# A change to a kernel

A Trainium2 kernel in raw Bass. Each change is traced through the code before it is run; then its result is given, and at the end why.

## The inputs

From the reference program:

~~~python
kernel_name = 'mk_seq_preln_d1_jaxref_r4_a655c6'
~~~

The reference program's inputs, by name, type and shape:

~~~text
L0_attn_x: float32 [4, 512, 512]
L0_attn_Wq: float32 [512, 512]
L0_attn_bq: float32 [512]
L0_attn_Wk: float32 [512, 512]
L0_attn_bk: float32 [512]
L0_attn_Wv: float32 [512, 512]
L0_attn_bv: float32 [512]
L0_attn_Wbeta: float32 [512, 4]
L0_attn_bbeta: float32 [4]
L0_attn_Walpha: float32 [512, 4]
L0_attn_balpha: float32 [4]
L0_ffn_gate_W_packed: int32 [4096, 256]
L0_ffn_gate_scales: float32 [4096, 16]
L0_ffn_up_W_packed: int32 [4096, 256]
L0_ffn_up_scales: float32 [4096, 16]
L0_ffn_down_W_packed: int32 [512, 2048]
L0_ffn_down_scales: float32 [512, 128]
~~~

## The kernel

This version passes the check below. Parts that the changes do not touch are left out, as marked.

~~~python
from contextlib import ExitStack
import concourse.bass as bass
from concourse import mybir
F32 = mybir.dt.float32
F16 = mybir.dt.float16
I32 = mybir.dt.int32
ALU = mybir.AluOpType
ACT = mybir.ActivationFunctionType
NT = 16
NG = 8
NI = NG * 16
XS = 2.0 ** 9
QS = 2.0 ** 10
WS = 2.0 ** 8
IS = 2.0 ** -2
LS = 2.0 ** 8
CODE = WS * 2.0 ** 14
GK = 0.7978845608028654
CUB = 0.044715
class Waits:
    def __init__(self, eng):
        self.eng, self.seen = eng, {}
    def wait_ge(self, sem, value):
        if self.seen.get(sem.name, 0) < value:
            self.eng.wait_ge(sem, value)
            self.seen[sem.name] = value
class Banks:
    def __init__(self, ring):
        self.ring, self.turn, self.freed = ring, 0, {bank: [] for bank in range(8)}
    def take(self, pe, *free):
        bank = self.ring[self.turn % len(self.ring)]
        self.turn += 1
        for sem, value in self.freed[bank]:
            pe.wait_ge(sem, value)
        self.freed[bank] = free
        return bank
KQ = [(kind, h) for h in range(4) for kind in "kq"]
QKV_EARLY = ([(kind, 0, h) for kind in "kq" for h in range(4)] + [("v", 0, h) for h in range(3)]
             + [("k", 1, 0)])
QKV_FIRST = [("k", 1, 2), ("q", 1, 2), ("k", 1, 3), ("q", 1, 3)]
XP = [(0, 0), (1, 0), (0, 1)]
WORDER = {1: 0, 0: 4, 2: 8}
LA, BETA, CD, TD, W2B = 0, 5, 6, 7, 8
GS = 1.0 / (XS * WS)
G0 = 0
def fills(T):
    b, c = T // 4, T % 4
    out = [QKV_FIRST[c]] if b == 0 else []
    if b in (1, 2):
        out += [(kind, b + 1, h) for kind, h in KQ[2 * c:2 * c + 2]]
    if T + 3 < NT:
        out.append(("v", (T + 3) // 4, (T + 3) % 4))
    return out
def nth(i):
    return i + 1 if i < 32 else (i ^ 1) + 1
def on_pool(i):
    return 8 <= i < 15 and i != 11 or 32 <= i < NI - 2
ILO = {}
for _i in sorted(range(NI), key=nth):
    ILO[_i] = 1 + sum(on_pool(j) == on_pool(_i) for j in ILO)
PRODUCT = {name: n + 1 for n, name in enumerate(("P1", "P5", "P7", "P6", "P4", "P3", "P2"))}
COMBINED = {name: n + 1 for n, name in enumerate(("U2", "U3", "odd", "ends", "even"))}
def pair_base(kind, m, each):
    return each * (2 * (m - 16) + (kind == "up"))
def whi_count(k, nib):
    if k < 12:
        return 2 * k + nib + 1
    g, c = k // 6 - 2, k % 6
    return 24 + 10 * g + (1, 2 + nib, 4, 5 + nib, 7 + nib, 9 + nib)[c]
def wlo_count(k, nib):
    if k < 12:
        return 2 * k + nib + 1
    g, c = k // 6 - 2, k % 6
    return 24 + 6 * g + {0: 1, 2: 2, 4: 3 + nib, 5: 5 + nib}[c]
def pair_count(k):
    return 2 * (k // 6 - 2) + k % 6 // 2 + 1
def block_kernel(nc, x, wqkv, bqk, bv, wab, bab, codes, scales, out):
    with ExitStack() as ctx:
        def sb(name, shape, dt):
            return ctx.enter_context(nc.sbuf_tensor(name, shape, dt))
        def sem(name):
            return ctx.enter_context(nc.semaphore(name))
        X1 = sb("X1", [128, NT, 512], F32)
        XT = sb("XT", [128, 2, 4, NT * 128], F16)
        WR0 = sb("WR0", [128, 2, 12, 512], F16)
        WR1 = sb("WR1", [128, 2, 12, 512], F16)
        REG = sb("REG", [128, 2, 2, 2048], F32)
        vv = sb("vv", [128, 4, 512], F32)
        load = sb("load", [128, 4, 512], I32)
        tb = sb("tb", [128, 512], I32)
        wf = sb("wf", [128, 2, 512], F32)
        fw = sb("fw", [128, 2, 512], F32)
# ... lines 93 to 95 left out
        wab_f = sb("wab_f", [128, 4, 8], F32)
        wab_h = sb("wab_h", [128, 2, 4, 8], F16)
        bst = sb("bst", [128, 2, 6], F32)
        mv = sb("mv", [128, 2, 2], F32)
        rs = sb("rs", [128, 2, 2], F32)
        half = sb("half", [128, 4], F32)
        kn_s = sb("kn_s", [128, 2, 5, 4], F32)
        bigA = sb("bigA", [128, 3072], F32)
        bigB = sb("bigB", [128, 2048], F32)
        bigC = sb("bigC", [128, 1024], F32)
        bigD = sb("bigD", [128, 1280], F32)
        def two(ap):
            return ap.rearrange("p (s n) -> p s n", s=2)
        st, xh = two(bigA[:, 0:1024]), two(bigA[:, 1024:2048])
        lau = bigA[:, 2048:3072].bitcast(F16).rearrange("p (s a n) -> p s a n", s=2, a=2)
        dec, att, kwb = two(bigB[:, 0:1024]), bigB[:, 1024:1536], bigB[:, 1536:2048]
        ident, upper, lower, ones = (bigC[:, 128 * j:128 * j + 128] for j in range(4))
        bvb = bigC[:, 512:1024]
        junk = bigD[:, 0:256].bitcast(mybir.dt.bfloat16)
        sm = bigD[:, 256:832].rearrange("p (a n) -> p a n", a=9)
        z = bigD[:, 832:960].rearrange("p (t g) -> p t g", g=8)
        la_h = two(bigD[:, 960:1024].bitcast(F16))
        lau_t, lower_h = bigD[:, 1024:1088], bigD[:, 1088:1152].bitcast(F16)
        WRX = bigA[:, :].bitcast(F16).rearrange("p (g a s k n) -> p g a s k n", g=2, a=2, s=3, k=2)
        R = [two(bigB[:, 512 * j:512 * j + 512]) for j in range(4)]
        GX = [two(bigD[:, 0:512].bitcast(F16)), two(bigD[:, 512:1024].bitcast(F16))]
        GX = [[two(half_set[:, a, :]) for a in range(2)] for half_set in GX]
        GX.append([two(bigB[:, 256:512].bitcast(F16)), two(bigD[:, 1024:1280].bitcast(F16))])
        raw, scl = [load[:, j, :] for j in (0, 2)], [load[:, j, :].bitcast(F32) for j in (1, 3)]
        vals = {"gate": two(load[:, 2:4, :].rearrange("p a n -> p (a n)").bitcast(F32)), "up": two(bigB[:, 1024:2048])}
        def wide(kind, g, a, j):
            if kind == "up":
                return WRX[:, g % 2, a, j]
            return XT[:, a, 0:2, 512 * j + 256:512 * j + 512] if g % 2 else GX[j][a]
        s5b, tS = bigB[:, 0:256], bigB[:, 512:1024]
        wf2 = two(bigC[:, :])
        TB = [REG[:, b % 2, b // 2, :].bitcast(F16).rearrange("p (a t k n) -> p a t k n", a=2, t=4, k=2)
              for b in range(4)]
        WR = [WR0, WR1]
# ... lines 135 to 141 left out
        PS = [ctx.enter_context(nc.psum_tensor(f"ps{i}", [128, 512], F32)) for i in range(8)]
        def h4(ap):
            return ap.rearrange("p (h t) -> p h t", h=4)
        def tiles(ap, odd):
            return ap.rearrange("p k (u e n) -> p k u e n", u=2, e=2)[:, :, :, odd, :]
        def flat4(ap):
            return ap.rearrange("p (k u n) -> p k u n", k=2, u=2)
        def small4(i, T):
            return sm[:, i, 4 * T:4 * T + 4]
        def slot(i):
            n, j = i // 4, i % 4
            return ihl_r[:, j] if n >= 3 and n % 2 else ihl_s[:, j]
        def pair(i):
            return (PS[2], PS[3]) if i < 12 or i % 2 else (PS[4], PS[5])
        def half_bank(kind, name):
            first = 2 if kind == "gate" else 0
            j, o = {"P1": (first, 0), "P5": (first + 1, 0), "P7": (4, 0), "P6": (5, 0), "P4": (first + 1, 0),
                    "P3": (first, 256), "P2": (first, 0)}[name]
            return PS[j][:, o:o + 256]
        def place(k):
            return k % 2 if k < 12 else 0
        def loaded(k):
            return 32 * (k // 2 + 1 if k < 12 else k - 5)
        u16 = tb[:, :].bitcast(F16)
        s_x = [sem(f"s_in{b}") for b in range(7)]
        s_w = [sem(f"s_w{j}") for j in range(3)]
        s_const, s_out = sem("s_const"), sem("s_out")
        s_chunk = [sem(f"s_chunk{k}") for k in range(2)]
        s_setup = sem("s_setup")
        s_stat = {tag: sem(f"s_stat_{tag}") for tag in ("n1", "n2")}
        s_rstd = {tag: sem(f"s_rstd_{tag}") for tag in ("n1", "n2")}
        s_xh = {tag: sem(f"s_xh_{tag}") for tag in ("n1", "n2")}
        s_turn = {tag: sem(f"s_turn_{tag}") for tag in ("n1", "n2")}
        s_hi = {tag: sem(f"s_hi_{tag}") for tag in ("n1", "n2")}
        s_lo = {tag: sem(f"s_lo_{tag}") for tag in ("n1", "n2")}
        s_logit, s_wabh, s_wab, s_wqh, s_wql = (sem(n) for n in ("s_logit", "s_wabh", "s_wab", "s_wqh", "s_wql"))
        s_mm = {kind: sem(f"s_mm_{kind}") for kind in "qkv"}
        s_qkv = {kind: sem(f"s_{kind}") for kind in "qkv"}
        s_gatev, s_gatea, s_gatep, s_cum = (sem(n) for n in ("s_gatev", "s_gatea", "s_gatep", "s_cum"))
        s_lau, s_D, s_dec, s_mask, s_decw = (sem(n) for n in ("s_lau", "s_D", "s_dec", "s_mask", "s_decw"))
        s_kn, s_S, s_ss, s_kscale = (sem(n) for n in ("s_kn", "s_S", "s_ss", "s_kscale"))
        s_kw, s_attn, s_dl, s_yl, s_yg = (sem(n) for n in ("s_kw", "s_attn", "s_dl", "s_yl", "s_yg"))
        s_state, s_yla, s_x1 = (sem(n) for n in ("s_state", "s_yla", "s_x1"))
        s_gu = {kind: sem(f"s_mm_{kind}") for kind in ("gate", "up")}
        s_sq, s_pp, s_tanh, s_wg, s_inter = (sem(n) for n in ("s_sq", "s_pp", "s_tanh", "s_wg", "s_inter"))
        s_gelu = sem("s_gelu")
        s_ihi, s_ilov, s_ilop, s_dn, s_ev = (sem(n) for n in ("s_ihi", "s_ilov", "s_ilop", "s_dn", "s_ev"))
        s_dq, s_whi, s_wlo, s_wl1 = (sem(n) for n in ("s_dq", "s_whi", "s_wlo", "s_wl1"))
        s_chain, s_shi, s_wsum = (sem(n) for n in ("s_chain", "s_shi", "s_wsum"))
        s_R, s_T, s_thi, s_tlo = (sem(n) for n in ("s_R", "s_T", "s_thi", "s_tlo"))
        s_prod, s_snap, s_comb = sem("s_prod"), sem("s_snap"), sem("s_comb")
        def ilo(i):
            return (s_ilop if on_pool(i) else s_ilov), ILO[i]
        def x1(T):
            return (s_x1, 3 * (T // 4) + T % 4) if T % 4 else (s_yla, T + 1)
        bank_of = {}
# ... lines 198 to 200 left out
        def _(eng):
# ... lines 202 to 215 left out
            def logits(T):
                pe.wait_ge(s_hi["n1"], T + 1)
                pe.wait_ge(s_lo["n1"], T + 1)
                pe.wait_ge(s_wab, 1)
                n = 0
                for kt in range(4):
                    for xp, wp in XP:
                        mm = eng.matmul(PS[4][:, 8 * T:8 * T + 8], XT[:, xp, kt, 128 * T:128 * T + 128],
                                        wab_h[:, wp, kt, :], start=(n == 0), stop=(n == 11))
                        n += 1
                mm.then_inc(s_logit, 1)
            def qkv(kind, b, h):
                pe.wait_ge(s_hi["n1"], 4 * b + 4)
                pe.wait_ge(s_lo["n1"], 4 * b + 4)
                j, done = "qkv".index(kind), 4 * b + h + 1
                bank = bank_of[kind, b, h] = banks.take(pe, (s_qkv[kind], done))
                n = 0
                for kt in range(4):
                    pe.wait_ge(s_wqh, WORDER[j] + kt + 1)
                    pe.wait_ge(s_wql, WORDER[j] + kt + 1)
                    for xp, wp in XP:
                        xs = XT[:, xp, kt, 512 * b:512 * b + 512]
                        if kind == "v":
                            lhs, rhs = xs[:, 128 * h:128 * h + 128], wq[:, wp, kt, 1024:1536]
                        else:
                            o = 512 * j + 128 * h
                            lhs, rhs = wq[:, wp, kt, o:o + 128], xs
                        mm = eng.matmul(PS[bank][:, :], lhs, rhs, start=(n == 0), stop=(n == 11))
                        n += 1
                mm.then_inc(s_mm[kind], 1)
            def gates_sum():
                pe.wait_ge(s_gatea, 3)
                pe.wait_ge(s_gatev, 1)
                pe.wait_ge(s_setup, 6)
                for i, m in enumerate((upper, ones, lower)):
                    mm = eng.matmul(PS[4][:, 64 * i:64 * i + 64], m[:, :], sm[:, 0, :], start=True, stop=True)
                mm.then_inc(s_cum, 1)
            def decay(T):
                s = T % 2
                bank = bank_of["dec", T] = banks.take(pe, (s_dec, T + 1))
                pe.wait_ge(s_setup, 7)
                pe.wait_ge(s_lau, T + 1)
                eng.matmul(PS[bank][:, :], lower_h[:, :], lau[:, s, 0, :], start=True, stop=False)
                eng.matmul(PS[bank][:, :], lower_h[:, :], lau[:, s, 1, :], start=False, stop=True).then_inc(s_D, 1)
            def head(T):
                b, c = T // 4, T % 4
                pe.wait_ge(s_qkv["q"], 4 * b + 4)
                pe.wait_ge(s_qkv["k"], 4 * b + 4)
                free = [(s_ss, T + 1)] + ([(s_kw, 3 * b + c + 1)] if c < 3 else [])
                kn = bank_of["kn", T] = banks.take(pe, *free)
                for h in range(4):
                    t = eng.transpose(PS[kn][:, 128 * h:128 * h + 128],
                                      kT[:, b % 2, h, 128 * c:128 * c + 128], ident[:, :])
                t.then_inc(s_kn, 1)
                if T >= 1:
                    pe.wait_ge(s_attn, T)
                else:
                    pe.wait_ge(s_gatea, 6)
                for h in range(4):
                    mm = eng.matmul(PS[4][:, 128 * h:128 * h + 128], kT[:, b % 2, h, 128 * c:128 * c + 128],
                                    qT[:, b % 2, h, 128 * c:128 * c + 128], start=True, stop=True)
                mm.then_inc(s_S, 1)
            def mid(T):
                b, c = T // 4, T % 4
                pe.wait_ge(s_qkv["v"], T + 1)
                if c < 3:
                    dl = bank_of["dl", T] = banks.take(pe, (s_state, 3 * b + c + 1))
                    pe.wait_ge(s_kw, 3 * b + c + 1)
                    for h in range(4):
                        mm = eng.matmul(PS[dl][:, 128 * h:128 * h + 128], kwb[:, 128 * h:128 * h + 128],
                                        vv[:, c, 128 * h:128 * h + 128], start=True, stop=True)
                    mm.then_inc(s_dl, 1)
                yl = bank_of["yl", T] = banks.take(pe, (s_yla, T + 1))
                pe.wait_ge(s_attn, T + 1)
                for h in range(4):
                    mm = eng.matmul(PS[yl][:, 128 * h:128 * h + 128], att[:, 128 * h:128 * h + 128],
                                    vv[:, c, 128 * h:128 * h + 128], start=True, stop=True)
                mm.then_inc(s_yl, 1)
                if c >= 1:
                    yg = bank_of["yg", T] = banks.take(pe, (s_x1, 3 * b + c))
                    pe.wait_ge(s_state, 3 * b + c)
                    for h in range(4):
                        mm = eng.matmul(PS[yg][:, 128 * h:128 * h + 128], qT[:, b % 2, h, 128 * c:128 * c + 128],
                                        st[:, (T - 1) % 2, 128 * h:128 * h + 128], start=True, stop=True)
                    mm.then_inc(s_yg, 1)
            def weights(k, nib):
                pe.wait_ge(s_whi, whi_count(k, nib))
                if k >= 12 and k % 6 in (1, 3):
                    pe.wait_ge(s_wsum, pair_count(k))
                else:
                    pe.wait_ge(s_wlo, wlo_count(k, nib))
            def upgate(i):
# ... lines 308 to 322 left out
                for o, bank, kind in ((0, pg, "gate"), (4, pu, "up")):
# ... lines 324 to 327 left out
                    for kt in range(4):
                        for xp, wp in XP:
                            mm = eng.matmul(bank[:, :], buf[:, wp, o + kt, 128 * j:128 * j + 128],
                                            XT[:, xp, kt, 512 * b:512 * b + 512], start=(n == 0), stop=(n == 11))
                            n += 1
                    mm.then_inc(s_gu[kind], 1)
            def products(kind, m):
                g, b, u = m // 8, m % 8 // 2, m % 2
# ... lines 336 to 348 left out
                def comb(j):
                    return lambda wp, kt: wide(kind, g, wp, j)[:, kt, 128 * u:128 * u + 128]
                def left(k, o):
                    return lambda wp, kt: buf[:, wp, base + k + kt, o:o + 128]
                def toks(k, o):
                    return lambda xp, kt: XT[:, xp, k + kt, t0 + o:t0 + o + 256]
                def sums(t):
                    return lambda xp, kt: TB[b][:, xp, t, kt, :]
                def product(name, w, x):
                    n = 0
                    for kt in range(2):
                        for xp, wp in XP:
                            mm = eng.matmul(half_bank(kind, name), w(wp, kt), x(xp, kt), start=(n == 0), stop=(n == 5))
                            n += 1
                    mm.then_inc(s_prod, 1)
                product("P1", left(0, e0), toks(0, 0))
                product("P5", left(0, o0), sums(0))
# ... lines 366 to 375 left out
            def down(n, tt):
# ... lines 377 to 380 left out
                for j in range(4):
# ... lines 382 to 384 left out
                    for ip, wp in ((0, 0), (0, 1), (1, 0)):
                        mm = eng.matmul(PS[bank][:, :], ih[:, ip, 128 * tt:128 * tt + 128], buf[:, wp, 8 + j, :],
                                        start=(m == 0), stop=(m == 11))
                        m += 1
                mm.then_inc(s_dn, 1)
            for T in range(4):
                turn("n1", T)
            for T in range(4, NT):
                qkv(*QKV_EARLY[T - 4])
                turn("n1", T)
                logits(T - 4)
            qkv("q", 1, 0)
            for T in range(NT - 4, NT):
                logits(T)
            qkv("k", 1, 1)
            gates_sum()
            qkv("q", 1, 1)
            decay(0)
            for T in range(NT):
                i, fill = T - 4, fills(T)
                head(T)
                if T + 1 < NT:
                    decay(T + 1)
                for f in fill[:2]:
                    qkv(*f)
                if not fill:
                    upgate(i)
                if T >= 1:
                    turn("n2", T - 1)
                for f in fill[2:]:
                    qkv(*f)
                if i > 0 and i % 4 == 0:
                    for tt in range(4):
                        down(i // 4 - 1, tt)
                if i >= 0 and fill:
                    upgate(i)
                mid(T)
            for tt in range(3):
# ... lines 423 to 440 left out
        def _(eng):
            ac = Waits(eng)
            def turn(tag, T):
                ac.wait_ge(s_turn[tag], T + 1)
                eng.copy(XT[:, 0, :, 128 * T:128 * T + 128], h4(PS[bank_of[tag, T]][:, :])).then_inc(s_hi[tag], 1)
            def weights_high(j, ks):
                ac.wait_ge(s_w[j], 16)
                for k in ks:
                    eng.mul(wq[:, 0, k, 512 * j:512 * j + 512], wsrc[j][:, k, :], QS).then_inc(s_wqh, 1)
            def project(kind, b, h):
                if kind == "q":
                    ac.wait_ge(s_const, 64)
                    ac.wait_ge(s_mm["q"], 4 * b + h + 1)
                    eng.activation(qT[:, b % 2, h, :], PS[bank_of["q", b, h]][:, :], ACT.Identity,
                                   bias=bqk_s[:, h:h + 1], scale=1.0 / (XS * QS)).then_inc(s_qkv["q"], 1)
            def gates():
                ac.wait_ge(s_gatev, 3)
                eng.activation(sm[:, 0, :], sm[:, 0, :], ACT.Exp).then_inc(s_gatea, 1)
                eng.activation(sm[:, 1, :], sm[:, 1, :], ACT.Exp).then_inc(s_gatea, 1)
                ac.wait_ge(s_gatev, 8)
                eng.activation(sm[:, 0, :], sm[:, 0, :], ACT.Ln).then_inc(s_gatea, 1)
                eng.activation(sm[:, 2, :], sm[:, 2, :], ACT.Ln).then_inc(s_gatea, 1)
                ac.wait_ge(s_gatea, 3)
                eng.mul(la_h[:, 0, :], sm[:, 0, :], LS).then_inc(s_gatea, 1)
                ac.wait_ge(s_cum, 1)
                eng.activation(sm[:, 6:9, :], PS[4][:, 0:192].rearrange("p (a n) -> p a n", a=3),
                               ACT.Exp).then_inc(s_gatea, 1)
            def decay(T):
                ac.wait_ge(s_D, T + 1)
                if T >= 2:
                    ac.wait_ge(s_attn, T - 1)
                eng.activation(dec[:, T % 2, :], PS[bank_of["dec", T]][:, :], ACT.Exp,
                               scale=1.0 / LS).then_inc(s_dec, 1)
            def norms_of_k(T):
                s, kn = T % 2, PS[bank_of["kn", T]]
                ac.wait_ge(s_kn, T + 1)
                if T >= 1:
                    ac.wait_ge(s_ss, T)
                if T >= 2:
                    ac.wait_ge(s_kscale, 4 * (T - 2) + 2)
                for h in range(4):
                    sq = eng.activation(junk[:, 128 * h:128 * h + 128], kn[:, 128 * h:128 * h + 128], ACT.Square,
                                        accum_out=kn_s[:, s, 0, h:h + 1])
                sq.then_inc(s_ss, 1)
            def square(i, pg):
                if i >= 2:
                    ac.wait_ge(*ilo(i - 2))
                eng.activation(fw[:, i % 2, :], pg, ACT.Square, scale=CUB ** 0.5 * GS).then_inc(s_sq, 1)
            def tanh(i):
                w = fw[:, i % 2, :]
                ac.wait_ge(s_pp, nth(i))
                eng.activation(w, w, ACT.Tanh, scale=GK * GS).then_inc(s_tanh, 1)
            def gelu(i, pg):
                if i >= 2:
                    ac.wait_ge(*ilo(i - 2))
                eng.activation(fw[:, i % 2, :], pg, ACT.Gelu_apprx_tanh, scale=GS).then_inc(s_gelu, 1)
            def inter_high(i):
                n = i // 4
                ac.wait_ge(s_inter, nth(i))
                before = n - 1 if n < 3 else (2 if n == 4 else (n - 2 if n > 4 else -1))
                if before >= 0:
                    ac.wait_ge(s_dn, 4 * before + 4)
                if n == 3:
                    ac.wait_ge(s_yl, NT)
                eng.copy(slot(i)[:, 0, :], fw[:, i % 2, :]).then_inc(s_ihi, 1)
            def act_tile(i):
                pg = pair(i)[0][:, :]
                ac.wait_ge(s_gu["gate"], i + 1)
                if i < G0:
                    square(i, pg)
                    tanh(i)
                else:
                    gelu(i, pg)
                inter_high(i)
            def dq_mul(k):
                g, buf = k // 6, WR[k // 6 % 2]
                for nib in range(2):
                    ac.wait_ge(s_dq, 6 * k + 5 + nib)
                    if g == 0:
                        ac.wait_ge(s_wql, 12)
                    if g == 1:
                        ac.wait_ge(s_mm["v"], 16)
                    if g >= 2:
                        ac.wait_ge(s_dn, 16 * (g - 1))
                    eng.copy(buf[:, 0, 2 * (k % 6) + nib, :], wf[:, nib, :]).then_inc(s_whi, 1)
            def dq_first(k):
                base, buf = k % 6 * 2, WR[k // 6 % 2]
                ac.wait_ge(s_dq, 6 * k + 6)
                ac.wait_ge(s_dn, 16 * (k // 6 - 1))
                eng.copy(tiles(buf[:, 0, base:base + 2, :], 0), tiles(wf[:, :, :], 0)).then_inc(s_whi, 1)
            def dq_second(k):
                base, buf = k % 6 * 2, WR[k // 6 % 2]
                for nib in range(2):
                    ac.wait_ge(s_dq, 6 * k + 5 + nib)
                    eng.copy(buf[:, 0, base + nib, :], wf2[:, nib, :]).then_inc(s_whi, 1)
            def dequant(k):
                if k >= 12 and k % 6 < 4:
                    (dq_second if k % 2 else dq_first)(k)
                else:
                    dq_mul(k)
            def dq_sums(k):
                g, base = k // 6, k % 6 // 2 * 4
                kind = "up" if base else "gate"
                a11, a21, a12 = tiles(wf[:, :, :], 0), tiles(wf[:, :, :], 1), tiles(wf2, 0)
                def high(j):
                    return wide(kind, g, 0, j).rearrange("p k (u n) -> p k u n", u=2)
                ac.wait_ge(s_chain, 4 * pair_count(k))
                for src, hi in ((a21, tiles(WR[g % 2][:, 0, base:base + 2, :], 1)), (a11, high(0)),
                                (flat4(tS), high(1)), (a12, high(2))):
                    eng.copy(hi, src).then_inc(s_shi, 1)
            def token_sums(b):
                ac.wait_ge(s_T, 4 * b + 4)
                ac.wait_ge(s_yg, 12)
                for t, q in enumerate((0, 3, 1, 2)):
                    eng.copy(TB[b][:, 0, t], R[q]).then_inc(s_thi, 1)
# ... lines 556 to 640 left out
        def _(eng):
            dv = Waits(eng)
            def stats(tag, T):
                s = T % 2
                if tag == "n1":
                    dv.wait_ge(s_x[(0, 4, 5, 6)[T] if T < 4 else T // 4], 16)
                else:
                    dv.wait_ge(*x1(T))
                eng.bn_stats(bst[:, s, :], X1[:, T, :]).then_inc(s_stat[tag], 1)
                dv.wait_ge(s_stat[tag], 2 * T + 1)
                eng.bn_aggr(mv[:, s, :], bst[:, s, :]).then_inc(s_stat[tag], 1)
            def apply(tag, T):
                s = T % 2
                dv.wait_ge(s_rstd[tag], 2 * T + 2)
                if T >= 2:
                    dv.wait_ge(s_turn[tag], T - 1)
                elif tag == "n2":
                    dv.wait_ge(s_turn["n1"], NT - 1 + T)
                eng.tensor_scalar(xh[:, s, :], X1[:, T, :], mv[:, s, 0:1], rs[:, s, 1:2], ALU.subtract,
                                  ALU.mult).then_inc(s_xh[tag], 1)
            def turn_low(tag, T):
                hi, lo = (XT[:, a, :, 128 * T:128 * T + 128] for a in range(2))
                dv.wait_ge(s_hi[tag], T + 1)
                eng.tensor_tensor(lo, h4(PS[bank_of[tag, T]][:, :]), hi, ALU.subtract).then_inc(s_lo[tag], 1)
            def weights_low(j, ks):
                dv.wait_ge(s_w[j], 16)
                for k in ks:
                    hi, lo = (wq[:, a, k, 512 * j:512 * j + 512] for a in range(2))
                    dv.wait_ge(s_wqh, WORDER[j] + k + 1)
                    eng.scalar_tensor_tensor(lo, wsrc[j][:, k, :], QS, hi, ALU.mult, ALU.subtract).then_inc(s_wql, 1)
            def project(kind, b, h):
                f, done = 1.0 / (XS * QS), 4 * b + h + 1
# ... lines 673 to 679 left out
                elif kind == "k":
                    dv.wait_ge(s_const, 64)
                    dv.wait_ge(s_mm["k"], done)
                    eng.tensor_scalar(kT[:, b % 2, h, :], PS[bank_of["k", b, h]][:, :], f, bqk_s[:, 4 + h:5 + h],
                                      ALU.mult, ALU.add).then_inc(s_qkv["k"], 1)
            def S(i):
                return sm[:, i, :].rearrange("p (t h) -> p t h", h=4)
            def gates():
                za, zb = z[:, :, 0:4], z[:, :, 4:8]
                dv.wait_ge(s_logit, NT)
                eng.scalar_tensor_tensor(
                    z[:, :, :], PS[4][:, 0:128].rearrange("p (t g) -> p t g", g=8), 1.0 / (XS * QS),
                    babb[:, :].unsqueeze(1).broadcast_to([128, NT, 8]), ALU.mult, ALU.add).then_inc(s_gatev, 1)
                dv.wait_ge(s_gatev, 1)
                eng.tensor_scalar(S(0), za, -1.0, 80.0, ALU.mult, ALU.min).then_inc(s_gatev, 1)
                eng.scalar_tensor_tensor(S(1), zb, -1.0, zb, ALU.mult, ALU.min).then_inc(s_gatev, 1)
                dv.wait_ge(s_gatea, 2)
                eng.tensor_scalar(sm[:, 0, :], sm[:, 0, :], 1.0, None, ALU.add).then_inc(s_gatev, 1)
                eng.tensor_scalar(sm[:, 2, :], sm[:, 1, :], 1.0, None, ALU.add).then_inc(s_gatev, 1)
                dv.wait_ge(s_gatev, 5)
                eng.reciprocal(sm[:, 0, :], sm[:, 0, :]).then_inc(s_gatev, 1)
                eng.tensor_scalar(sm[:, 3, :], sm[:, 2, :], -1.0, None, ALU.add).then_inc(s_gatev, 1)
                dv.wait_ge(s_gatev, 7)
                eng.tensor_scalar(sm[:, 0, :], sm[:, 0, :], 1e-6, None, ALU.add).then_inc(s_gatev, 1)
                eng.tensor_scalar(sm[:, 4, :], sm[:, 3, :], 0.0, None, ALU.is_equal).then_inc(s_gatev, 1)
                eng.tensor_scalar(sm[:, 3, :], sm[:, 3, :], 1e-9, None, ALU.max).then_inc(s_gatev, 1)
                dv.wait_ge(s_gatev, 10)
                eng.reciprocal(sm[:, 3, :], sm[:, 3, :]).then_inc(s_gatev, 1)
                dv.wait_ge(s_gatea, 4)
                dv.wait_ge(s_gatev, 11)
                eng.tensor_tensor(sm[:, 2, :], sm[:, 2, :], sm[:, 3, :], ALU.mult).then_inc(s_gatev, 1)
                dv.wait_ge(s_gatev, 12)
                eng.tensor_tensor(sm[:, 2, :], sm[:, 2, :], sm[:, 4, :], ALU.add).then_inc(s_gatev, 1)
                dv.wait_ge(s_gatev, 13)
                eng.tensor_tensor(sm[:, 2, :], sm[:, 2, :], sm[:, 1, :], ALU.mult).then_inc(s_gatev, 1)
                dv.wait_ge(s_gatev, 14)
                eng.scalar_tensor_tensor(S(5), zb, 0.0, S(2), ALU.max, ALU.add).then_inc(s_gatev, 1)
                dv.wait_ge(s_gatea, 6)
                dv.wait_ge(s_gatev, 15)
                eng.tensor_tensor(sm[:, 8, :], sm[:, 8, :], sm[:, 5, :], ALU.mult).then_inc(s_gatev, 1)
            def weigh(T):
                b, c, s = T // 4, T % 4, T % 2
                if c < 3:
                    dv.wait_ge(s_kn, T + 1)
                    dv.wait_ge(s_kscale, 4 * T + 3)
                    dv.wait_ge(s_ss, T + 1)
                    if T >= 1:
                        dv.wait_ge(s_dl, 3 * b + c)
                    eng.tensor_tensor(h4(kwb[:, :]), h4(PS[bank_of["kn", T]][:, :]),
                                      kn_s[:, s, 4, :].unsqueeze(2).broadcast_to([128, 4, 128]),
                                      ALU.mult).then_inc(s_kw, 1)
                dv.wait_ge(s_S, T + 1)
                dv.wait_ge(s_decw, T + 1)
                if T >= 1:
                    dv.wait_ge(s_yl, T)
                eng.tensor_tensor(att[:, :], PS[4][:, :], dec[:, s, :], ALU.mult).then_inc(s_attn, 1)
            def mid(T):
                b, c, s = T // 4, T % 4, T % 2
                if c < 3:
# ... lines 739 to 744 left out
                    else:
# ... lines 746 to 748 left out
                        for h in range(4):
                            hs = slice(128 * h, 128 * h + 128)
                            last = eng.scalar_tensor_tensor(
                                st[:, s, hs], st[:, 1 - s, hs], sm[:, TD, 4 * T + h:4 * T + h + 1], dl[:, hs],
                                ALU.mult, ALU.add)
                        last.then_inc(s_state, 1)
                dv.wait_ge(s_yl, T + 1)
                eng.tensor_tensor(X1[:, T, :], X1[:, T, :], PS[bank_of["yl", T]][:, :], ALU.add).then_inc(s_yla, 1)
                dv.wait_ge(s_yla, T + 1)
                if c >= 1:
                    yg = PS[bank_of["yg", T]]
                    dv.wait_ge(s_yg, 3 * b + c)
                    for h in range(4):
                        hs = slice(128 * h, 128 * h + 128)
                        last = eng.scalar_tensor_tensor(
                            X1[:, T, hs], yg[:, hs], sm[:, CD, 4 * T + h:4 * T + h + 1], X1[:, T, hs],
                            ALU.mult, ALU.add)
                    last.then_inc(s_x1, 1)
                stats("n2", T)
            def gelu_in(i, pg):
                w = fw[:, i % 2, :]
                dv.wait_ge(s_sq, nth(i))
                eng.scalar_tensor_tensor(w, w, 1.0, pg, ALU.add, ALU.mult).then_inc(s_pp, 1)
            def gelu_out(i, pg):
                w = fw[:, i % 2, :]
                dv.wait_ge(s_tanh, nth(i))
                eng.scalar_tensor_tensor(w, w, 1.0, pg, ALU.add, ALU.mult).then_inc(s_wg, 1)
                dv.wait_ge(s_wg, nth(i))
            def inter(i, pu):
                w, f = fw[:, i % 2, :], (0.5 * GS * GS if i < G0 else GS) * IS
                if i >= G0:
                    dv.wait_ge(s_gelu, nth(i) - G0)
                eng.scalar_tensor_tensor(w, w, f, pu, ALU.mult, ALU.mult).then_inc(s_inter, 1)
            def inter_low(i):
                if not on_pool(i):
                    ih = slot(i)
                    dv.wait_ge(s_ihi, nth(i))
                    eng.tensor_tensor(ih[:, 1, :], fw[:, i % 2, :], ih[:, 0, :], ALU.subtract).then_inc(s_ilov, 1)
            def act_tile(i):
                pg, pu = pair(i)
                if i < G0:
                    gelu_in(i, pg[:, :])
                    gelu_out(i, pg[:, :])
                dv.wait_ge(s_gu["up"], i + 1)
                inter(i, pu[:, :])
                inter_low(i)
            def gather(n, tt):
                T = 4 * (n % 4) + tt
                dv.wait_ge(s_dn, 4 * n + tt + 1)
                eng.scalar_tensor_tensor(X1[:, T, :], PS[bank_of["dn", n, tt]][:, :], 1.0 / (WS * IS), X1[:, T, :],
                                         ALU.mult, ALU.add).then_inc(s_ev, 1)
            def dq_bits(k):
                s = place(k)
                dv.wait_ge(s_chunk[s], loaded(k))
                eng.scalar_tensor_tensor(raw[s], raw[s], 12, raw[s], ALU.logical_shift_left,
                                         ALU.bitwise_or).then_inc(s_dq, 1)
                dv.wait_ge(s_dq, 6 * k + 1)
                eng.tensor_scalar(tb[:, :], raw[s], 9, 0x0E000E00, ALU.logical_shift_left,
                                  ALU.bitwise_and).then_inc(s_dq, 1)
                eng.tensor_scalar(raw[s], raw[s], 12, -0x7FFF8000, ALU.logical_shift_left,
                                  ALU.bitwise_and).then_inc(s_dq, 1)
                dv.wait_ge(s_dq, 6 * k + 3)
                eng.tensor_tensor(tb[:, :], tb[:, :], raw[s], ALU.bitwise_or).then_inc(s_dq, 1)
            def dq_finish(k):
# ... lines 813 to 824 left out
                for nib in range(2):
# ... lines 826 to 830 left out
                    eng.scalar_tensor_tensor(dst[:, nib, :], u16[:, nib::2], CODE, scl[s], ALU.mult,
                                             ALU.mult).then_inc(s_dq, 1)
            def token_sums(b):
                dv.wait_ge(s_R, 4 * b + 4)
                for n, (out, x, y) in enumerate(((0, 1, 0), (1, 3, 1), (3, 3, 0), (2, 2, 3))):
                    if n:
                        dv.wait_ge(s_T, 4 * b + n)
                    eng.tensor_tensor(R[out], R[x], R[y], ALU.subtract).then_inc(s_T, 1)
            def combine(kind, m):
                v, at = vals[kind], pair_base(kind, m, 5)
# ... lines 841 to 872 left out
            eng.scalar_tensor_tensor(wab_h[:, 1, :, :], wab_f[:, :, :], QS, wab_h[:, 0, :, :], ALU.mult,
                                     ALU.subtract).then_inc(s_wab, 1)
            stats("n1", 4)
            for T in range(4, NT):
# ... lines 877 to 972 left out
        def _(eng):
            pl = Waits(eng)
            def norm_scale(tag, T):
                s = T % 2
                pl.wait_ge(s_stat[tag], 2 * T + 2)
                eng.tensor_scalar(rs[:, s, 0:1], mv[:, s, 1:2], 1e-5, XS ** -2, ALU.add,
                                  ALU.mult).then_inc(s_rstd[tag], 1)
                pl.wait_ge(s_rstd[tag], 2 * T + 1)
                eng.tensor_tensor(rs[:, s, 1:2], rs[:, s, 0:1], half[:, 0:1], ALU.pow).then_inc(s_rstd[tag], 1)
            def gates():
                pl.wait_ge(s_gatea, 5)
                eng.tensor_scalar(lau_t[:, :], sm[:, 0, :], LS, None, ALU.mult).then_inc(s_gatep, 1)
                pl.wait_ge(s_gatep, 1)
                eng.tensor_tensor(la_h[:, 1, :], lau_t[:, :], la_h[:, 0, :], ALU.subtract).then_inc(s_gatep, 1)
            def decay_rows(T):
                pl.wait_ge(s_gatep, 2)
                pl.wait_ge(s_setup, 5)
                if T >= 2:
                    pl.wait_ge(s_D, T - 1)
                for p in range(2):
                    last = eng.tensor_tensor(
                        h4(lau[:, T % 2, p, :]), upper[:, :].unsqueeze(1).broadcast_to([128, 4, 128]),
                        la_h[:, p, 4 * T:4 * T + 4].unsqueeze(2).broadcast_to([128, 4, 128]), ALU.mult)
                last.then_inc(s_lau, 1)
            def decay_mask(T):
                s = T % 2
                pl.wait_ge(s_dec, T + 1)
                eng.affine_select(out=h4(dec[:, s, :]), in_=h4(dec[:, s, :]), compare_op=ALU.is_ge, fill=0.0,
                                  base=0, pattern=[[0, 4], [1, 128]], channel_multiplier=-1).then_inc(s_mask, 1)
            def head(T):
                b, c, s = T // 4, T % 4, T % 2
                pl.wait_ge(s_ss, T + 1)
                pl.wait_ge(s_gatev, 16)
                if T >= 2 and (T - 2) % 4 < 3:
                    pl.wait_ge(s_kw, 3 * ((T - 2) // 4) + (T - 2) % 4 + 1)
                eng.tensor_scalar(kn_s[:, s, 1, :], kn_s[:, s, 0, :], 1e-24, None, ALU.max).then_inc(s_kscale, 1)
                pl.wait_ge(s_kscale, 4 * T + 1)
                eng.tensor_tensor(kn_s[:, s, 2, :], kn_s[:, s, 1, :], half[:, :], ALU.pow).then_inc(s_kscale, 1)
                pl.wait_ge(s_kscale, 4 * T + 2)
                eng.tensor_tensor(kn_s[:, s, 4, :], kn_s[:, s, 2, :], small4(W2B, T), ALU.mult).then_inc(s_kscale, 1)
                eng.tensor_tensor(kn_s[:, s, 3, :], kn_s[:, s, 2, :], small4(BETA, T), ALU.mult).then_inc(s_kscale, 1)
                if T >= 1:
                    norm_scale("n2", T - 1)
                pl.wait_ge(s_mask, T + 1)
                pl.wait_ge(s_kscale, 4 * T + 4)
                eng.tensor_tensor(h4(dec[:, s, :]), h4(dec[:, s, :]),
                                  kn_s[:, s, 3, :].unsqueeze(2).broadcast_to([128, 4, 128]),
                                  ALU.mult).then_inc(s_decw, 1)
            def inter_low(i):
                if on_pool(i):
                    ih = slot(i)
                    pl.wait_ge(s_ihi, nth(i))
                    eng.tensor_tensor(ih[:, 1, :], fw[:, i % 2, :], ih[:, 0, :], ALU.subtract).then_inc(s_ilop, 1)
            def dequant(k):
                base, buf = k % 6 * 2, WR[k // 6 % 2]
                if k >= 12 and k % 6 in (0, 2):
                    hi, lo = (tiles(buf[:, a, base:base + 2, :], 0) for a in range(2))
                    pl.wait_ge(s_whi, whi_count(k, 0))
                    eng.tensor_tensor(lo, tiles(wf[:, :, :], 0), hi, ALU.subtract).then_inc(s_wlo, 1)
                elif k >= 12 and k % 6 in (1, 3):
                    for nib in range(2):
                        pl.wait_ge(s_whi, whi_count(k, nib))
                        eng.tensor_tensor(buf[:, 1, base + nib, :], wf2[:, nib, :], buf[:, 0, base + nib, :],
                                          ALU.subtract).then_inc(s_wl1, 1)
                else:
                    for nib in range(2):
                        pl.wait_ge(s_whi, whi_count(k, nib))
                        eng.tensor_tensor(buf[:, 1, base + nib, :], wf[:, nib, :], buf[:, 0, base + nib, :],
                                          ALU.subtract).then_inc(s_wlo, 1)
            def dq_chain(k):
                a11, a21, a12, a22 = tiles(wf[:, :, :], 0), tiles(wf[:, :, :], 1), tiles(wf2, 0), tiles(wf2, 1)
# ... lines 1044 to 1046 left out
                pl.wait_ge(s_dq, 6 * k + 6)
                eng.tensor_tensor(flat4(tS), a11, a21, ALU.subtract).then_inc(s_chain, 1)
                pl.wait_ge(s_chain, at + 1)
                eng.tensor_tensor(a21, a21, a22, ALU.add).then_inc(s_chain, 1)
                pl.wait_ge(s_chain, at + 2)
                eng.tensor_tensor(a11, a21, a11, ALU.subtract).then_inc(s_chain, 1)
                pl.wait_ge(s_chain, at + 3)
                pl.wait_ge(s_wl1, 2 * pair_count(k))
                eng.tensor_tensor(a12, a12, a11, ALU.subtract).then_inc(s_chain, 1)
            def dq_sums(k):
                g, base = k // 6, k % 6 // 2 * 4
                kind = "up" if base else "gate"
                a11, a21, a12 = tiles(wf[:, :, :], 0), tiles(wf[:, :, :], 1), tiles(wf2, 0)
                def split(j):
                    return [wide(kind, g, a, j).rearrange("p k (u n) -> p k u n", u=2) for a in range(2)]
                parts = [(a21, [tiles(WR[g % 2][:, a, base:base + 2, :], 1) for a in range(2)]), (a11, split(0)),
                         (flat4(tS), split(1)), (a12, split(2))]
                for j, (src, (hi, lo)) in enumerate(parts):
                    pl.wait_ge(s_shi, 4 * (pair_count(k) - 1) + j + 1)
                    last = eng.tensor_tensor(lo, src, hi, ALU.subtract)
                last.then_inc(s_wsum, 1)
            def token_sums(b):
                quad = [(0, 0), (0, 256), (2, 0), (2, 256)]
                pl.wait_ge(s_hi["n2"], 4 * b + 4)
                pl.wait_ge(s_lo["n2"], 4 * b + 4)
                pl.wait_ge(s_yl, NT)
                pl.wait_ge(s_attn, NT)
                if b:
                    pl.wait_ge(s_tlo, 4 * b)
                for q, (k, o) in enumerate(quad):
                    hi, lo = (XT[:, a, k:k + 2, 512 * b + o:512 * b + o + 256] for a in range(2))
                    eng.tensor_tensor(R[q], hi, lo, ALU.add).then_inc(s_R, 1)
            def token_low(b):
                for t, q in enumerate((0, 3, 1, 2)):
                    pl.wait_ge(s_thi, 4 * b + t + 1)
                    eng.tensor_tensor(TB[b][:, 1, t], R[q], TB[b][:, 0, t], ALU.subtract).then_inc(s_tlo, 1)
            eng.memset(ident[:, :], 0.0).then_inc(s_setup, 1)
            eng.memset(ones[:, :], 1.0).then_inc(s_setup, 1)
# ... lines 1085 to 1092 left out
            pl.wait_ge(s_setup, 6)
            eng.tensor_scalar(lower_h[:, :], lower[:, :], 1.0, None, ALU.mult).then_inc(s_setup, 1)
            for T in range(NT):
                norm_scale("n1", T)
# ... lines 1097 to 1142 left out
        def _(eng):
            sp = Waits(eng)
            xv = x.rearrange("(b i p) d -> b p i d", b=4, p=128)
            wv = wqkv.rearrange("(k p) n -> k p n", p=128)
            ov = out.rearrange("(t p) d -> t p d", p=128)
            def load_x(b):
                eng.dma_start(X1[:, 4 * b:4 * b + 4, :], xv[b]).then_inc(s_x[b], 16)
            def load_w(j):
                eng.dma_start(wsrc[j], wv[:, :, 512 * j:512 * j + 512].rearrange("k p n -> p k n")).then_inc(s_w[j], 16)
            def load_chunk(k):
                s = place(k)
                if k >= 2:
                    sp.wait_ge(s_dq, 6 * (k - 2 if k <= 12 else k - 1) + 6)
                eng.dma_start(raw[s], codes[k // 6, k % 6]).then_inc(s_chunk[s], 16)
                src = scales[k // 6, k % 6]
                rep = bass.AP(src.tensor, src.offset, [[512, 8], [0, 16], [1, 512]])
                eng.dma_start(scl[s], rep).then_inc(s_chunk[s], 16)
            for T in range(4):
                eng.dma_start(X1[:, T, :], xv[0, :, T, :]).then_inc(s_x[(0, 4, 5, 6)[T]], 16)
            load_w(1)
            eng.dma_start(wab_f[:, :, :], wab.rearrange("(k p) n -> p k n", p=128)).then_inc(s_const, 16)
            eng.dma_start(bqk_s[:, :], bqk).then_inc(s_const, 16)
            eng.dma_start(bvb[:, :], bv.broadcast_to([128, 512])).then_inc(s_const, 16)
            eng.dma_start(babb[:, :], bab.broadcast_to([128, 8])).then_inc(s_const, 16)
            load_x(1)
            load_w(0)
            load_w(2)
            load_x(2)
            load_x(3)
            for k in range(48):
                load_chunk(k)
            for T in range(NT):
                sp.wait_ge(s_ev, 4 * (NI // 4 - 4) + T + 1)
                eng.dma_start(ov[T], X1[:, T, :]).then_inc(s_out, 16)
            sp.wait_ge(s_out, 16 * NT)
def kernel(**inputs):
    import numpy as np
    import concourse.bacc as bacc
    from concourse.bass_utils import run_bass_kernel_spmd as run
    a = {k[3:]: np.asarray(v) for k, v in inputs.items()}
    n = np.arange(4096).reshape(16, 128, 2).transpose(0, 2, 1).reshape(-1)
    def gu_codes(w):
        return w[n].T.reshape(2, 128, 8, 512).transpose(2, 0, 1, 3)
    def gu_scales(w):
        return w[n].T.reshape(2, 8, 8, 512).transpose(2, 0, 1, 3)
    codes = np.concatenate([gu_codes(a["ffn_gate_W_packed"]), gu_codes(a["ffn_up_W_packed"]),
                            a["ffn_down_W_packed"].T.reshape(8, 2, 128, 512)], axis=1)
    scales = np.concatenate([gu_scales(a["ffn_gate_scales"]), gu_scales(a["ffn_up_scales"]),
                             a["ffn_down_scales"].T.reshape(8, 2, 8, 512)], axis=1)
    arrays = {
        "x": a["attn_x"].reshape(2048, 512),
        "wqkv": np.concatenate([a["attn_Wq"], a["attn_Wk"], a["attn_Wv"]], axis=1),
        "bqk": np.concatenate([a["attn_bq"].reshape(4, 128), a["attn_bk"].reshape(4, 128)]).T,
        "bv": a["attn_bv"].reshape(1, 512),
        "wab": np.concatenate([a["attn_Walpha"], a["attn_Wbeta"]], axis=1),
        "bab": np.concatenate([a["attn_balpha"], a["attn_bbeta"]]).reshape(1, 8),
        "codes": codes,
        "scales": scales,
    }
    arrays = {k: np.ascontiguousarray(v) for k, v in arrays.items()}
    nc = bacc.Bacc("TRN2", target_bir_lowering=False, num_devices=1)
    args = [nc.dram_tensor(k, v.shape, mybir.dt.from_np(v.dtype), kind="ExternalInput").ap() for k, v in arrays.items()]
    out = nc.dram_tensor("y", (2048, 512), F32, kind="ExternalOutput").ap()
    block_kernel(nc, *args, out)
    r = run(nc, [arrays], core_ids=[0])
    return r.results[0]["y"].reshape(4, 512, 512)
~~~

## The check

Each version is built for the chip and then run in the instruction-level simulator with its race detector on. The run must end, and the outputs must be finite and agree with the reference within bounds. A version can fail by a data race, a semaphore race, a deadlock, NaN or inf, wrong values, a read of memory that it has not written, or a refusal by the build. The simulator fills memory that was never written with NaN and refuses most reads of bytes that still belong to an earlier tile. The race detector takes semaphore waits and drains, with what follows from them, as order. Queue order serves between TensorE's matmuls and transposes, except in the row-tile case below; on another engine it does not order a compute instruction's write after an earlier compute instruction's read, whatever the distance. It also counts as data races, when nothing orders them, two engines on one PSUM bank and 32-partition quadrant, reads included; two matmuls from different row tiles of one tiling mode into one bank and quadrant; and two Pool instructions in which different Q7 cores both read or both write the same 16 partitions, the cores being counted from each operand's start partition. A wait on an engine's compute instruction covers its earlier compute instructions. Most reads of SBUF or PSUM bytes last written under another tensor's name are refused, padding included.

## Change 1, to the kernel above

~~~diff
--- before.py
+++ after.py
@@ -74,7 +74,7 @@
     return 24 + 6 * g + {0: 1, 2: 2, 4: 3 + nib, 5: 5 + nib}[c]
 def pair_count(k):
     return 2 * (k // 6 - 2) + k % 6 // 2 + 1
-def block_kernel(nc, x, wqkv, bqk, bv, wab, bab, codes, scales, out):
+def block_kernel(nc, x, wqkv, bqk, bv, wab, bab, codes, scales, out, cla):
     with ExitStack() as ctx:
         def sb(name, shape, dt):
             return ctx.enter_context(nc.sbuf_tensor(name, shape, dt))
@@ -108,6 +108,7 @@
             return ap.rearrange("p (s n) -> p s n", s=2)
         st, xh = two(bigA[:, 0:1024]), two(bigA[:, 1024:2048])
         lau = bigA[:, 2048:3072].bitcast(F16).rearrange("p (s a n) -> p s a n", s=2, a=2)
+        rows, cla_t = two(bigA[:, 2048:3072]), fw[0:64, 0, 0:128]
         dec, att, kwb = two(bigB[:, 0:1024]), bigB[:, 1024:1536], bigB[:, 1536:2048]
         ident, upper, lower, ones = (bigC[:, 128 * j:128 * j + 128] for j in range(4))
         bvb = bigC[:, 512:1024]
@@ -178,6 +179,8 @@
         s_mm = {kind: sem(f"s_mm_{kind}") for kind in "qkv"}
         s_qkv = {kind: sem(f"s_{kind}") for kind in "qkv"}
         s_gatev, s_gatea, s_gatep, s_cum = (sem(n) for n in ("s_gatev", "s_gatea", "s_gatep", "s_cum"))
+        s_cla, s_clout = sem("s_cla"), sem("s_clout")
+        s_rows = [sem(f"s_rows{s}") for s in range(2)]
         s_lau, s_D, s_dec, s_mask, s_decw = (sem(n) for n in ("s_lau", "s_D", "s_dec", "s_mask", "s_decw"))
         s_kn, s_S, s_ss, s_kscale = (sem(n) for n in ("s_kn", "s_S", "s_ss", "s_kscale"))
         s_kw, s_attn, s_dl, s_yl, s_yg = (sem(n) for n in ("s_kw", "s_attn", "s_dl", "s_yl", "s_yg"))
@@ -249,6 +252,7 @@
                 pe.wait_ge(s_setup, 6)
                 for i, m in enumerate((upper, ones, lower)):
                     mm = eng.matmul(PS[4][:, 64 * i:64 * i + 64], m[:, :], sm[:, 0, :], start=True, stop=True)
+                mm = eng.matmul(PS[4][0:64, 192:320], sm[:, 0, :], upper[:, :], start=True, stop=True)
                 mm.then_inc(s_cum, 1)
             def decay(T):
                 s = T % 2
@@ -271,6 +275,7 @@
                     pe.wait_ge(s_attn, T)
                 else:
                     pe.wait_ge(s_gatea, 6)
+                    pe.wait_ge(s_cla, 2)
                 for h in range(4):
                     mm = eng.matmul(PS[4][:, 128 * h:128 * h + 128], kT[:, b % 2, h, 128 * c:128 * c + 128],
                                     qT[:, b % 2, h, 128 * c:128 * c + 128], start=True, stop=True)
@@ -403,8 +408,8 @@
             for T in range(NT):
                 i, fill = T - 4, fills(T)
                 head(T)
-                if T + 1 < NT:
-                    decay(T + 1)
+                if T == 0:
+                    decay(1)
                 for f in fill[:2]:
                     qkv(*f)
                 if not fill:
@@ -466,11 +471,14 @@
                 eng.activation(sm[:, 6:9, :], PS[4][:, 0:192].rearrange("p (a n) -> p a n", a=3),
                                ACT.Exp).then_inc(s_gatea, 1)
             def decay(T):
-                ac.wait_ge(s_D, T + 1)
-                if T >= 2:
+                if T < 2:
+                    ac.wait_ge(s_D, T + 1)
+                    eng.activation(dec[:, T % 2, :], PS[bank_of["dec", T]][:, :], ACT.Exp,
+                                   scale=1.0 / LS).then_inc(s_dec, 1)
+                else:
+                    ac.wait_ge(s_lau, T + 1)
                     ac.wait_ge(s_attn, T - 1)
-                eng.activation(dec[:, T % 2, :], PS[bank_of["dec", T]][:, :], ACT.Exp,
-                               scale=1.0 / LS).then_inc(s_dec, 1)
+                    eng.activation(dec[:, T % 2, :], rows[:, T % 2, :], ACT.Exp).then_inc(s_dec, 1)
             def norms_of_k(T):
                 s, kn = T % 2, PS[bank_of["kn", T]]
                 ac.wait_ge(s_kn, T + 1)
@@ -714,6 +722,9 @@
                 eng.tensor_tensor(sm[:, 2, :], sm[:, 2, :], sm[:, 1, :], ALU.mult).then_inc(s_gatev, 1)
                 dv.wait_ge(s_gatev, 14)
                 eng.scalar_tensor_tensor(S(5), zb, 0.0, S(2), ALU.max, ALU.add).then_inc(s_gatev, 1)
+                dv.wait_ge(s_cum, 1)
+                eng.tensor_copy(cla_t, PS[4][0:64, 192:320]).then_inc(s_cla, 1)
+                eng.tensor_copy(sm[:, 1, :], PS[4][:, 0:64]).then_inc(s_cla, 1)
                 dv.wait_ge(s_gatea, 6)
                 dv.wait_ge(s_gatev, 15)
                 eng.tensor_tensor(sm[:, 8, :], sm[:, 8, :], sm[:, 5, :], ALU.mult).then_inc(s_gatev, 1)
@@ -987,13 +998,18 @@
             def decay_rows(T):
                 pl.wait_ge(s_gatep, 2)
                 pl.wait_ge(s_setup, 5)
-                if T >= 2:
-                    pl.wait_ge(s_D, T - 1)
-                for p in range(2):
-                    last = eng.tensor_tensor(
-                        h4(lau[:, T % 2, p, :]), upper[:, :].unsqueeze(1).broadcast_to([128, 4, 128]),
-                        la_h[:, p, 4 * T:4 * T + 4].unsqueeze(2).broadcast_to([128, 4, 128]), ALU.mult)
-                last.then_inc(s_lau, 1)
+                if T < 2:
+                    for p in range(2):
+                        last = eng.tensor_tensor(
+                            h4(lau[:, T, p, :]), upper[:, :].unsqueeze(1).broadcast_to([128, 4, 128]),
+                            la_h[:, p, 4 * T:4 * T + 4].unsqueeze(2).broadcast_to([128, 4, 128]), ALU.mult)
+                    last.then_inc(s_lau, 1)
+                else:
+                    row = h4(rows[:, T % 2, :])
+                    pl.wait_ge(s_rows[T % 2], 16 * (T // 2))
+                    pl.wait_ge(s_cla, 2)
+                    eng.tensor_tensor(row, row, small4(1, T).unsqueeze(2).broadcast_to([128, 4, 128]),
+                                      ALU.subtract).then_inc(s_lau, 1)
             def decay_mask(T):
                 s = T % 2
                 pl.wait_ge(s_dec, T + 1)
@@ -1157,6 +1173,13 @@
                 src = scales[k // 6, k % 6]
                 rep = bass.AP(src.tensor, src.offset, [[512, 8], [0, 16], [1, 512]])
                 eng.dma_start(scl[s], rep).then_inc(s_chunk[s], 16)
+            def load_rows(T):
+                if T >= 4:
+                    sp.wait_ge(s_dec, T - 1)
+                else:
+                    sp.wait_ge(s_D, T - 1)
+                eng.dma_start(rows[:, T % 2, :], cla[512 * T:512 * T + 512].unsqueeze(0).broadcast_to([128, 512])
+                              ).then_inc(s_rows[T % 2], 16)
             for T in range(4):
                 eng.dma_start(X1[:, T, :], xv[0, :, T, :]).then_inc(s_x[(0, 4, 5, 6)[T]], 16)
             load_w(1)
@@ -1169,7 +1192,21 @@
             load_w(2)
             load_x(2)
             load_x(3)
-            for k in range(48):
+            load_chunk(0)
+            load_chunk(1)
+            sp.wait_ge(s_cla, 1)
+            eng.dma_start(cla.rearrange("(r c) -> r c", c=128), cla_t).then_inc(s_clout, 16)
+            sp.wait_ge(s_clout, 16)
+            load_rows(2)
+            load_rows(3)
+            k = 2
+            for T in range(NT):
+                if 4 <= T + 3 < NT:
+                    load_rows(T + 3)
+                if T in (0, 1, 2, 3, 5, 7):
+                    load_chunk(k)
+                    k += 1
+            for k in range(8, 48):
                 load_chunk(k)
             for T in range(NT):
                 sp.wait_ge(s_ev, 4 * (NI // 4 - 4) + T + 1)
@@ -1203,6 +1240,7 @@
     nc = bacc.Bacc("TRN2", target_bir_lowering=False, num_devices=1)
     args = [nc.dram_tensor(k, v.shape, mybir.dt.from_np(v.dtype), kind="ExternalInput").ap() for k, v in arrays.items()]
     out = nc.dram_tensor("y", (2048, 512), F32, kind="ExternalOutput").ap()
-    block_kernel(nc, *args, out)
+    cla = nc.dram_tensor("cla", (8192,), F32).ap()
+    block_kernel(nc, *args, out, cla)
     r = run(nc, [arrays], core_ids=[0])
     return r.results[0]["y"].reshape(4, 512, 512)
~~~

### Trace

1. The hunks in order.
 - Signature and end of `kernel`: a DRAM tensor `cla`, 8192 F32.
 - Views: `rows` = bigA[:, 2048:3072] as two 512-column F32 slots, over `lau`; `cla_t` = fw[0:64, 0, 0:128].
 - Semaphores `s_cla`, `s_clout`, `s_rows[0..1]`.
 - PE `gates_sum`: a fourth matmul to PS[4][0:64, 192:320]; `s_cum` moves to it.
 - PE `head`: for T = 0 also waits `s_cla` 2. PE loop: only `decay(1)` remains there.
 - ACT `decay`: for T >= 2 reads `rows` instead of PSUM.
 - DVE `gates`: two copies out of PS[4], to `cla_t` and `sm[:, 1, :]`.
 - Pool `decay_rows`: for T >= 2 one subtract on `rows`.
 - SP: `load_rows`, the store of `cla_t`, and a new order of the first eight chunks.

2. Matmul shapes. `sm[:, 0, :]` is [128, 64] stationary and `upper` [128, 128] moving, so the output is [64, 128], columns 192 to 319 of 512. It fits bank 4. Its `start=True` clears written-bits, but the three earlier groups are finished and nothing accumulates later, and the bytes stay, as the Trainium skill's PSUM page states (only bits are cleared). `s_cum` on the fourth covers the first three, since matmuls complete in order.

3. Arithmetic. Row j = 4T + h of `cla_t` holds the cumulative log-alpha over tokens. Stored with 128 columns per row, `cla[512*T : 512*T+512]` is h-major, 128 each, matching `h4(rows)`. `sm[:, 1, 4T+h]` is the same sum at the partition's own token, from `upper` in columns 0:64. The subtraction gives cum(t) - cum(p), the exponent needed for t >= p. No scale is needed, and ACT's new Exp drops `1.0 / LS`, consistently.

4. Could the part t < p matter? There the old matmul gave an empty sum, exponent 0; now cum(t) - cum(p) is positive, up to 127 times |log alpha|. With log alpha near -0.7 that is about 89, where an fp32 Exp overflows. `affine_select` with `fill=0.0` replaces those elements rather than multiplying them, so the outputs would stay finite, but an inf could appear in `dec` on the way. The size of the gate logits is not printed, so this remains possible only. It would occur no earlier than `decay(2)`.

5. Who reads PS[4] after `s_cum`? ACT:
 `ac.wait_ge(s_cum, 1)` then `eng.activation(sm[:, 6:9, :], PS[4][:, 0:192]...)` incrementing `s_gatea` to 6 (two Exp, two Ln, one mul come first).
 DVE, new:
 `dv.wait_ge(s_cum, 1)`, `eng.tensor_copy(cla_t, PS[4][0:64, 192:320])`, `eng.tensor_copy(sm[:, 1, :], PS[4][:, 0:64])`, then `dv.wait_ge(s_gatea, 6)`.
 Is there an order from ACT's read to the copies? DVE's highest earlier waits are `s_gatea` 4 and `s_gatev` 14, then `s_cum` 1. `s_gatea` 4 is the second Ln, before ACT's read. The wait for 6 comes after both copies.
 Is there an order from the copies to ACT's read? ACT waits for `s_gatev` 8, `s_gatea` 3 and `s_cum` 1; none of these follows from the copies, which increment only `s_cla`. The PE waits `s_cla` 2 in `head(0)`, after `gates_sum`, so nothing returns from there either.
 Both engines are released by the same increment. The bank is 4 for both; quadrants 0 and 1 are shared by the first copy, all four by the second. Disjoint columns do not help: the PSUM page counts collisions per bank and quadrant, reads with reads included. This is an unordered pair on every schedule.

6. Other accesses by the DVE copies. `sm[:, 1, :]` was last read by the multiply that increments `s_gatev` to 14, and 14 is waited before the copies. ACT's Exp of it was `s_gatea` 2. Its next reader, Pool, waits `s_cla` 2. Row 1 is none of BETA 5, CD 6, TD 7, W2B 8. That overwrite closes.

7. `cla_t` in `fw`: SP waits `s_cla` 1 before storing it. The first later user of `fw` is `gelu(0)`, for `upgate(0)` at T = 4. PE's `head(4)` waits `s_attn` 4, which needs `decay(2)`, hence rows loaded after `s_clout` 16. The store has read the bytes by then. SP waits `s_clout` 16 before the first `load_rows`, so the DRAM read after write is ordered.

8. `rows` slots. T = 2: SP waits `s_D` 1, so the decay(0) matmuls have read lau slot 0 (columns 2048:2560, exactly rows slot 0). T = 3: `s_D` 2, slot 1. T = 4: waits `s_dec` 3, so ACT's `decay(2)` has read slot 0. T = 15: `s_dec` 14, so decay(13) is done. Pool's waits: T = 2 and 3 want 16, T = 4 wants 32, T = 15 wants 112; slot 1 gets seven loads (3, 5, ..., 15), 112. Successive loads into one slot are separated by a consumed earlier one, so the semaphores are met singly.

9. Could it hang? `head(0)` waits `s_cla` 2, produced by DVE after `s_cum`; `gates_sum` precedes it on PE. `decay(1)` follows `head(0)`, giving `s_D` 2 for `load_rows(3)`. Chunks issued: 0, 1, then six in the loop (2 to 7), then 8 to 47; all 48 appear once and in order. `s_D` now ends at 2, and any left-out wait for more would hang; lines 1044 to 1046 (`dq_chain`) and the Pool and DVE bodies are left out, so that is not settled. It would in any case come later than step 5.

10. Weighing. The certain fault is the unordered pair of PS[4] reads by ACT's Exp and DVE's two new copies, met in the gate phase before `head(0)`. The possible inf at `decay(2)` and any unseen wait come after it. The forecast is a data race by PSUM bank conflict.

Verdict before the run: it fails with a data race (chance of passing: 4 in 100).

### Result

The version failed with a data race.

~~~text
PsumBankConflict: PSUM bank conflict (core 0): DVE READ(ps4) and the earlier Activation READ(ps4) both use PSUM bank 4, partitions 0-31, and nothing orders them: the earlier instruction is Activation instruction #39 and engine DVE is only synchronized with Activation instructions through #37.
Prior Instruction I-8561 : ACT Activation wait:S[s_cum]>=1 out=[dt.float32@bigD_set+640:[[1280, 128], [1, 192]]] in=[dt.float32@ps4_set:[[512, 128], [1, 192]], 0, 1, 0] func=ActivationFunctionType.Exp  update:S[s_gatea]++1
Current Instruction I-10379 : DVE TensorCopy wait:S[s_cum]>=1 out=[dt.float32@fw_set:[[1024, 64], [1, 128]]] in=[dt.float32@ps4_set+192:[[512, 64], [1, 128]]]  update:S[s_cla]++1
~~~

## Trying a fix

Step 5 found this pair. ACT #39 is the Exp that raises `s_gatea` to 6; DVE knows ACT only through #37, `s_gatea` 4. The first copy therefore shares bank 4, partitions 0-31, unordered. The wait for 6 must precede both copies.

~~~diff
--- before.py
+++ after.py
@@ -724,7 +724,7 @@
                 eng.scalar_tensor_tensor(S(5), zb, 0.0, S(2), ALU.max, ALU.add).then_inc(s_gatev, 1)
                 dv.wait_ge(s_cum, 1)
+                dv.wait_ge(s_gatea, 6)
                 eng.tensor_copy(cla_t, PS[4][0:64, 192:320]).then_inc(s_cla, 1)
                 eng.tensor_copy(sm[:, 1, :], PS[4][:, 0:64]).then_inc(s_cla, 1)
-                dv.wait_ge(s_gatea, 6)
                 dv.wait_ge(s_gatev, 15)
                 eng.tensor_tensor(sm[:, 8, :], sm[:, 8, :], sm[:, 5, :], ALU.mult).then_inc(s_gatev, 1)
~~~

Both copies now follow ACT's read of PS[4], and `head(0)` already waits for ACT and for `s_cla` 2 before it rewrites the bank. No cycle arises: ACT's sixth increment needs nothing from the copies, and DVE waited for it just afterwards anyway. The remaining risks were hidden by the first fault: left-out waits on `s_D`, the order of chunks against row loads on SP, and an overflowing Exp before `affine_select`. A pass is likelier than not. Chance of passing: 80 in 100.

The patched version passed the check.

The run confirms that ordering both copies after ACT's Exp removes the race; the patched version was not run on a chip. The patch cures the fault and keeps the whole change. It gives up only a possible overlap of the two copies with that Exp, which bank 4 does not allow. The kept wait for `s_cum` 1 is redundant beside `s_gatea` 6, since ACT waits for it before the Exp.

## Why change 1 failed

The deciding rule is the check's, as printed: two engines on one PSUM bank and 32-partition quadrant count as a race, reads included. Before the change DVE read nothing of bank 4 between `s_cum` and its wait for `s_gatea` 6.

On a chip, the Trainium skill's PSUM page reports `PSUM_COLLISION` and mostly wrong data where such reads overlap; whether these two would overlap was not run.

The trace in hindsight. The verdict before the run was right, and step 5 decided it.

The pass of the patched version settles two doubts in the simulator, for these inputs: the unmasked exponents of step 4 made no output non-finite or out of bounds, and no left-out wait on `s_D` above 2 hung, as step 9 feared. That version keeps both features. Step 7's claim about the next user of `fw` leans on partly left-out bodies.

To carry over. When a change gives an engine a new access to a PSUM bank, find what orders it against every other engine's access to a shared 32-partition quadrant of that bank, reads against reads included, even where their columns are disjoint. Two engines released by the same semaphore are not ordered by it.
